# A change to a kernel

A Trainium2 kernel in raw Bass. Each change is traced through the code before it is run; then its result is given, and at the end why.

## The inputs

The reference program's inputs, by name, type and shape:

~~~text
L0_attn_h: float32 [32, 256, 128]
L0_attn_Wl: float32 [128, 128]
L0_attn_Wr: float32 [128, 128]
L0_attn_att_l: float32 [1, 16]
L0_attn_att_r: float32 [1, 16]
L0_attn_Wf: float32 [128, 128]
L0_attn_ln_gamma: float32 [128]
L0_attn_ln_beta: float32 [128]
L0_ffn_w_gate: float32 [352, 128]
L0_ffn_w_up: float32 [352, 128]
L0_ffn_w_down: float32 [128, 352]
L1_attn_Wqkv_w: float32 [384, 128]
L1_attn_Wqkv_b: float32 [384]
L1_attn_out_w: float32 [128, 128]
L1_attn_out_b: float32 [128]
L1_attn_distance_decay: float32 [1]
L1_ffn_wg: float32 [8, 128]
L1_ffn_bg: float32 [8]
L1_ffn_Wgate: float32 [8, 512, 128]
L1_ffn_Wup: float32 [8, 512, 128]
L1_ffn_Wdown: float32 [8, 128, 512]
~~~

## The kernel

This version passes the check below. Parts that the changes do not touch are left out, as marked.

~~~python
import concourse.bass as bass
from concourse import mybir
from contextlib import ExitStack
F32 = mybir.dt.float32
BF16 = mybir.dt.bfloat16
I32 = mybir.dt.int32
U32 = mybir.dt.uint32
ALU = mybir.AluOpType
ACT = mybir.ActivationFunctionType
X = mybir.AxisListType.X
P = 128
LN_EPS = 1e-5
BANK = 512
class Count:
    def __init__(self, sem):
        self.sem, self.base, self.n, self.per, self.rounds, self.it = sem, 0, 0, 0, 0, None
    def mark(self, ins):
        ins.then_inc(self.sem, 1)
        self.n += 1
    def enter(self, it, per, rounds):
        self.base, self.n, self.it, self.per, self.rounds = self.base + self.n, 0, it, per, rounds
    def leave(self):
        assert self.n == self.per, (self.sem, self.n, self.per)
        self.base, self.n, self.it = self.base + self.per * self.rounds, 0, None
    def value(self):
        v = self.base + self.n
        return v if self.it is None else self.it * self.per + v
def build(nc, h, w_lr_t, att, wf_t, ln_gamma, ln_beta, w_gate_up, w_down, w_qkv_t, qk_bias, v_bias,
          w_out_t, out_bias, distance_decay, wg_t, bg, w_gate_t, w_up_t, w_down_t, out, stage=99, dbg=None):
    TOK, D = h.shape
    NT = TOK // P
    NB = NT // 2
    S = 2 * P
    H0, HD0 = 8, 16
    H1, HD1 = 16, 8
    FI = w_down.shape[1]
    BLK = 16
# ... lines 38 to 41 left out
    with ctx:
        def sb(name, shape, dt=F32):
            return ctx.enter_context(nc.sbuf_tensor(name, shape, dt))
        def sem(name):
            return ctx.enter_context(nc.semaphore(name))
        bank = [ctx.enter_context(nc.psum_tensor(f"bank{i}", [P, BANK], F32)) for i in range(8)]
        x = sb("x", [P, NT * D])
        y = sb("y", [P, (NT + 2) * D])
        ident = sb("ident", [P, P])
# ... lines 51 to 58 left out
        def ln_finish(dve, done, var_ready, std_ready, n, mean=mean, rstd=rstd):
            dve.wait_ge(done.sem, done.value())
# ... lines 61 to 63 left out
            dve.wait_ge(done.sem, done.value())
            done.mark(dve.tensor_scalar(mean[:, :], ln_a[:, :], 0.5, None, ALU.mult))
            done.mark(dve.scalar_tensor_tensor(ln_b[:, :], ln_b[:, :], 0.25, ln_b[:, :], ALU.mult, ALU.mult))
            dve.wait_ge(done.sem, done.value())
            dve.scalar_tensor_tensor(ln_a[:, :], rstd[:, :], 1.0 / D, ln_b[:, :], ALU.mult,
                                     ALU.add).then_inc(var_ready, 1)
            dve.wait_ge(std_ready, n)
            done.mark(dve.reciprocal(rstd[:, :], ln_b[:, :]))
            dve.wait_ge(done.sem, done.value())
        def ln_sqrt(act, var_ready, std_ready, n):
            act.wait_ge(var_ready, n)
            act.activation(ln_b[:, :], ln_a[:, :], ACT.Sqrt, bias=eps[:, 0:1]).then_inc(std_ready, 1)
# ... lines 76 to 78 left out
        def sb0(name, shape, dt=F32):
            return l0.enter_context(nc.sbuf_tensor(name, shape, dt))
# ... lines 81 to 88 left out
        DC = -(-FI // P)
# ... lines 90 to 99 left out
        XCH = 4 if NT % 8 == 0 else 1
# ... lines 101 to 109 left out
        def fp4_steps(dve, done, src, amax, scale, inv, t1, t2, dst, nblk, last=None):
            s3, a3, b3, o3 = (v.rearrange("p (n k) -> p n k", k=BLK) for v in (src, t1, t2, dst))
            done.mark(dve.tensor_reduce(amax, s3, X, ALU.max, apply_absolute_value=True))
            dve.wait_ge(done.sem, done.value())
            done.mark(dve.tensor_scalar(scale, amax, 1.0 / 6.0, 1e-12, ALU.mult, ALU.max))
            dve.wait_ge(done.sem, done.value())
            done.mark(dve.reciprocal(inv, scale))
            dve.wait_ge(done.sem, done.value())
            done.mark(dve.tensor_scalar(inv, inv, 1.0 - 2.0 ** -22, None, ALU.mult))
            dve.wait_ge(done.sem, done.value())
            done.mark(dve.tensor_tensor(a3, s3, inv.unsqueeze(2).broadcast_to((P, nblk, BLK)), ALU.mult))
            dve.wait_ge(done.sem, done.value())
            done.mark(dve.tensor_scalar(t2.bitcast(I32), t1.bitcast(I32), 0x7F800000, None, ALU.bitwise_and))
            dve.wait_ge(done.sem, done.value())
            done.mark(dve.tensor_scalar(t2, t2, 1.0, 1.5 * 2.0 ** 22, ALU.max, ALU.mult))
            dve.wait_ge(done.sem, done.value())
            done.mark(dve.tensor_tensor(t1, t1, t2, ALU.add))
            dve.wait_ge(done.sem, done.value())
            done.mark(dve.tensor_tensor(t1, t1, t2, ALU.subtract))
            dve.wait_ge(done.sem, done.value())
            done.mark(dve.tensor_tensor(o3, a3, scale.unsqueeze(2).broadcast_to((P, nblk, BLK)), ALU.mult))
        with nc.Block() as block:
            @block.sync
            def _(sp):
# ... lines 134 to 138 left out
                step = NT // XCH
# ... lines 140 to 144 left out
                sp.dma_start(att_sb[:, :], att.broadcast_to((P, 2 * D))).then_inc(w_loaded, 16)
                sp.dma_start(wf[:, :], wf_t).then_inc(w_loaded, 16)
                sp.dma_start(gamma[:, :], ln_gamma.broadcast_to((P, D))).then_inc(w_loaded, 16)
                sp.dma_start(beta[:, :], ln_beta.broadcast_to((P, D))).then_inc(w_loaded, 16)
                sp.wait_ge(w_loaded, 80)
            @block.gpsimd
            def _(pool):
                pool.memset(w_nat[:, (GUT - 1) * D:GUT * D], 0.0).then_inc(pad_zeroed, 1)
                pool.memset(ident[:, :], 0.0).then_inc(ident_zeroed, 1)
# ... lines 154 to 159 left out
            def _(dve):
# ... lines 161 to 163 left out
                step = NT // XCH
# ... lines 165 to 174 left out
            def _(act):
                act.wait_ge(consts_ready, 3)
                for c in range(3):
                    act.wait_ge(wT_ready, c + 1)
                    if c < 2:
                        act.activation(wgu[:, c * 3 * P:(c + 1) * 3 * P], bank[c][:, 0:3 * P],
                                       ACT.Copy).then_inc(wT_copied, 1)
                    else:
                        act.activation(wdn[:, 0:(DC - 1) * D], bank[2][:, 0:(DC - 1) * D], ACT.Copy)
                        act.activation(wdn[0:DR, (DC - 1) * D:DC * D], bank[2][0:DR, (DC - 1) * D:DC * D],
                                       ACT.Copy).then_inc(wT_copied, 1)
                ln_sqrt(act, var_ready, std_ready, 1)
            @block.tensor
            def _(pe):
# ... lines 189 to 200 left out
        RU = 4 if NB % 4 == 0 else 2
        RDS = NB // RU
        xn = [sb0(f"xn{j}", [P, S]) for j in range(RU)]
# ... lines 204 to 209 left out
        def norm_tiles(dve, t0, dst, src=None, mu=None, rs=None):
            src, mu, rs = src or x, mu or mean, rs or rstd
            for k in range(2):
                ins = dve.tensor_scalar(dst[:, k * D:(k + 1) * D], src[:, bass.ds((t0 + k) * D, D)],
                                        mu[:, bass.ds(t0 + k, 1)], rs[:, bass.ds(t0 + k, 1)],
                                        ALU.subtract, ALU.mult)
            return ins
        with nc.Block() as block:
            @block.vector
            def _(dve):
                dve.sem_inc(scored, 1)
                with dve.Fori(0, RDS) as it:
                    for j in range(RU):
                        norm_tiles(dve, (it * RU + j) * 2, xn[j]).then_inc(xn_ready, 1)
# ... lines 224 to 227 left out
                    for j in range(RU):
                        dve.wait_ge(weighted, it * RU + j + 1)
                        dve.tensor_reduce(s_all[:, bass.ds((it * RU + j) * 4 * H0, 4 * H0)],
                                          ff[j][:, :].rearrange("p (g k) -> p g k", k=HD0), X,
                                          ALU.add).then_inc(scored, 1)
            @block.gpsimd
            def _(pool):
# ... lines 235 to 241 left out
            def _(act):
                act.sem_inc(ff_ready, 1)
                with act.Fori(0, RDS) as it:
                    for j in range(RU):
                        act.wait_ge(xnT_ready, it * RU + j + 1)
                        act.activation(xnT[j][:, :], bank[j][:, 0:S], ACT.Copy).then_inc(xnT_copied, 1)
                    for j in range(RU):
# ... lines 249 to 253 left out
                        act.activation(ff[j][:, :], bank[4 + j][:, :], ACT.Copy).then_inc(ff_ready, 1)
            @block.tensor
            def _(pe):
# ... lines 257 to 270 left out
        CH = min(P, NB * H0)
# ... lines 272 to 291 left out
        with nc.Block() as block:
            @block.tensor
            def _(pe):
# ... lines 295 to 308 left out
            def _(dve):
# ... lines 310 to 312 left out
                for c in range(NCH):
                    ins = dve.tensor_reduce(mx[0:CH, c:c + 1], bank[c][0:CH, 0:S], X, ALU.max)
                smx.mark(ins)
                dve.wait_ge(smx.sem, smx.value())
# ... lines 317 to 321 left out
                dve.wait_ge(smx.sem, smx.value())
                for k in range(2):
                    smx.mark(dve.tensor_tensor(tiles(srm[:, :])[:, :, k, :], s_v[:, :, k, 1, :], by_batch(m_bc[:, :]), ALU.subtract))
                for k in range(2):
                    smx.mark(dve.tensor_tensor(tiles(rowmax[:, :])[:, :, k, :], s_v[:, :, k, 0, :], by_batch(m_bc[:, :]), ALU.add))
                dve.wait_ge(smx.sem, smx.value())
                for k in range(2):
                    smx.mark(dve.tensor_tensor(tiles(a_all[:, :])[:, :, k, :], s_v[:, :, k, 0, :], by_batch(m_bc[:, :]), ALU.add))
                dve.wait_ge(smx.sem, smx.value())
                smx.mark(dve.tensor_tensor(a_all[:, :], a_all[:, :], rowmax[:, :], ALU.subtract))
                dve.wait_ge(z_ready, 1)
                smx.mark(dve.tensor_copy(den[:, :], bank[5][:, 0:HT]))
                dve.wait_ge(smx.sem, smx.value())
                smx.mark(dve.tensor_tensor(by_batch(z_all[:, :]), tiles(den[:, :])[:, :, 0, :], tiles(den[:, :])[:, :, 1, :], ALU.add))
                dve.wait_ge(smx.sem, smx.value())
# ... lines 337 to 339 left out
                dve.wait_ge(smx.sem, smx.value())
                smx.mark(dve.reciprocal(den[:, :], den[:, :]))
                dve.wait_ge(smx.sem, smx.value())
                smx.mark(dve.tensor_tensor(w_all[:, :], a_all[:, :], den[:, :], ALU.mult))
            @block.scalar
            def _(act):
# ... lines 346 to 351 left out
        mean2 = sb0("mean2", [P, NT])
        rstd2 = sb0("rstd2", [P, NT])
# ... lines 354 to 357 left out
        with nc.Block() as block:
            @block.gpsimd
            def _(pool):
                with pool.Fori(0, RDS) as it:
                    pool.wait_ge(ctx_ready, it * RU + 1)
                    for j in range(RU):
                        n = it * RU + j
                        pool.tensor_tensor(ef[j][:, :].rearrange("p (g k) -> p g k", k=HD0),
                                           y[:, bass.ds(n * S, S)].rearrange("p (g k) -> p g k", k=HD0),
                                           e_all[:, bass.ds(n * 2 * H0, 2 * H0)].unsqueeze(2).broadcast_to((P, 2 * H0, HD0)),
                                           ALU.mult).then_inc(ef_ready, 1)
            @block.tensor
            def _(pe):
                pe.sem_inc(ctx_ready, 1)
                with pe.Fori(0, RDS) as it:
# ... lines 373 to 379 left out
                    for j in range(RU):
                        pe.wait_ge(hsa_ready, it * RU + j + 1)
                        for k in range(2):
                            mm = pe.transpose(bank[4 + j][:, k * P:(k + 1) * P], hsa[j][:, k * D:(k + 1) * D], ident[:, :])
# ... lines 384 to 391 left out
            def _(act):
                with act.Fori(0, RDS) as it:
                    for j in range(RU):
                        act.wait_ge(hsaT_ready, it * RU + j + 1)
                        act.activation(ff[j][:, S:2 * S], bank[4 + j][:, 0:S], ACT.Copy).then_inc(hsaT_copied, 1)
                ln_sqrt(act, var_ready, std_ready, 2)
            @block.vector
            def _(dve):
                dve.sem_inc(att_sum, 1)
                with dve.Fori(0, RDS) as it:
                    stat2.enter(it, 2 * RU, RDS)
                    for j in range(RU):
                        norm_tiles(dve, (it * RU + j) * 2, xn[j]).then_inc(xn_again, 1)
                    for j in range(RU):
                        n = it * RU + j
                        dve.wait_ge(ctx_ready, n + 2)
                        for k in range(2):
                            ins = dve.tensor_tensor(hsa[j][:, k * D:(k + 1) * D].rearrange("p (h c) -> p h c", h=H0),
                                                    bank[j][:, 0:D].rearrange("p (h c) -> p h c", h=H0),
                                                    w_all[:, bass.ds((n * 2 + k) * H0, H0)].unsqueeze(2)
                                                    .broadcast_to((P, H0, HD0)), ALU.mult)
                        ins.then_inc(hsa_ready, 1)
                    for j in range(RU):
                        n = it * RU + j
                        dve.wait_ge(fh_ready, n + 1)
                        dve.wait_ge(xn_again, n + 1)
                        dve.tensor_tensor(y[:, bass.ds(n * S, S)], bank[4 + j][:, S:2 * S], xn[j][:, :],
                                          ALU.add).then_inc(att_sum, 1)
                    for j in range(RU):
                        n = it * RU + j
                        dve.wait_ge(att_sum, n + 2)
                        for k in range(2):
                            stat2.mark(dve.bn_stats(stats[:, bass.ds((n * 2 + k) * 6, 6)],
                                                    y[:, bass.ds((n * 2 + k) * D, D)]))
                stat2.leave()
                ln_finish(dve, stat2, var_ready, std_ready, 2, mean2, rstd2)
        if stage == 1:
            dsem = sem("dsem")
            with nc.Block() as block:
                @block.sync
                def _(sp):
                    sp.dma_start(out.rearrange("(t p) d -> p t d", p=P), y[:, 0:NT * D].rearrange("p (t d) -> p t d", d=D)).then_inc(dsem, 16)
                    sp.wait_ge(dsem, 16)
            l0.close()
            return
# ... lines 437 to 465 stand in the diff
                lambda: dve.reciprocal(inv, scale),
                lambda: dve.tensor_scalar(inv, inv, 1.0 - 2.0 ** -22, None, ALU.mult),
                lambda: dve.tensor_tensor(a3, s3, inv.unsqueeze(2).broadcast_to((P, nblk, BLK)), ALU.mult),
                lambda: dve.tensor_scalar(t2.bitcast(I32), t1.bitcast(I32), 0x7F800000, None, ALU.bitwise_and),
# ... lines 470 to 607 stand in the diff
                @block.sync
                def _(sp):
                    sp.dma_start(out.rearrange("(t p) d -> p t d", p=P), x[:, :].rearrange("p (t d) -> p t d", d=D)).then_inc(dsem, 16)
                    sp.wait_ge(dsem, 16)
            l0.close()
            return
        l0.close()
        RG = TOK + P
        TILES = (2 * TOK + NE * (P - 1)) // P
        TAIL = -(-(TILES - 4 * NB) // 4)
        TT = 4 * (NB + TAIL)
        DUMMY = NE * RG
        x_rows = nc.dram_tensor("moe_x_rows", [DUMMY + P, D], F32).ap()
        y_rows = nc.dram_tensor("moe_y_rows", [TT * P, D], F32).ap()
        parts_dram = nc.dram_tensor("qk_parts", [2, D, 3, 2, S], BF16).ap()
        wgm = sb("wgm", [P, NE * HID])
        wum = sb("wum", [P, NE * HID])
        wdm = sb("wdm", [P, NE * HID])
        wqkv = sb("wqkv", [P, 3 * D])
        wo = sb("wo", [P, D])
        qkb = sb("qkb", [P, 2])
        vb = sb("vb", [P, D])
        ob = sb("ob", [P, D])
        wgt = sb("wgt", [P, NE])
        bgb = sb("bgb", [P, NE])
        dd = sb("dd", [P, 1])
        decay = sb("decay", [P, 2 * S])
        w1 = sb("w1", [P, NT])
        w2 = sb("w2", [P, NT])
        slot1 = sb("slot1", [P, NT], U32)
        slot2 = sb("slot2", [P, NT], U32)
        table = sb("table", [P, 2 * TT], I32)
        back1 = sb("back1", [P, NT], U32)
        back2 = sb("back2", [P, NT], U32)
        w1_loaded = [sem(f"l1_loaded{i}") for i in range(2)]
        rt = ExitStack()
        def sbr(name, shape, dt=F32):
            return rt.enter_context(nc.sbuf_tensor(name, shape, dt))
        xnR = [sbr(f"xnR{j}", [P, S]) for j in range(RU)]
        xnR_in = [sbr(f"xnR_in{j}", [P, S]) for j in range(RU)]
        tri = sbr("tri", [P, P])
        zero_tile = sbr("zero_tile", [P, D])
        NL = NT * NE
# ... lines 651 to 659 left out
        m1, m2, mu_ = sbr("m1", [P, NT]), sbr("m2", [P, NT]), sbr("mu_", [P, NT])
# ... lines 661 to 668 left out
        et, first, trow, tcol = (sbr(f"tt{i}", [P, TT]) for i in range(4))
        slotf = sbr("slotf", [P, NT])
# ... lines 671 to 678 left out
        with nc.Block() as block:
            @block.sync
            def _(sp):
                for dst, src in ((wqkv[:, :], w_qkv_t), (wo[:, :], w_out_t), (qkb[:, :], qk_bias),
                                 (vb[:, :], v_bias.broadcast_to((P, D))), (ob[:, :], out_bias.broadcast_to((P, D))),
                                 (wgt[:, :], wg_t), (bgb[:, :], bg.broadcast_to((P, NE))),
                                 (dd[:, :], distance_decay.broadcast_to((P, 1)))):
                    sp.dma_start(dst, src).then_inc(w1_loaded[0], 16)
                for dst, src in ((wgm, w_gate_t), (wum, w_up_t), (wdm, w_down_t)):
                    flat = src.rearrange("p e n -> p (e n)") if len(src.shape) == 3 else src.rearrange("p e c n -> p (e c n)")
                    sp.dma_start(dst[:, :], flat).then_inc(w1_loaded[1], 16)
# ... lines 690 to 694 left out
            def _(pool):
# ... lines 696 to 701 left out
                pool.memset(y[:, NT * D:(NT + 2) * D], 0.0).then_inc(iotas, 1)
# ... lines 703 to 707 left out
                for t in range(NT):
                    for s in (slot1, slot2):
                        pool.indirect_dma_start(x_rows[:, :], bass.IndirectOffsetOnAxis(ap=s[:, t:t + 1], axis=0),
                                                y[:, t * D:(t + 1) * D], None).then_inc(scattered, 16)
                for e in range(NE):
                    pool.indirect_dma_start(x_rows[:, :], bass.IndirectOffsetOnAxis(ap=padrow_i[:, e:e + 1], axis=0),
                                            zero_tile[:, :], None).then_inc(pads_done, 16)
                pool.wait_ge(scattered, 32 * NT)
                pool.wait_ge(pads_done, 16 * NE)
            @block.scalar
            def _(act):
                with act.Fori(0, RDS) as it:
                    for j in range(RU):
                        act.wait_ge(rxT_ready, it * RU + j + 1)
                        act.activation(xnR[j][:, :], bank[j][:, 0:S], ACT.Copy).then_inc(rxT_copied, 1)
                act.wait_ge(rt_c.sem, DIST_AT)
                act.activation(decay[:, :], dist[:, :], ACT.Exp, scale=-1.0).then_inc(dec_exp, 1)
# ... lines 725 to 727 left out
            def _(pe):
# ... lines 729 to 749 left out
            def _(dve):
# ... lines 751 to 756 left out
                dve.sem_inc(lg_done, 1)
                with dve.Fori(0, RDS) as it:
                    for j in range(RU):
                        n = it * RU + j
                        norm_tiles(dve, n * 2, xnR_in[j])
                        norm_tiles(dve, n * 2, y[:, bass.ds(n * S, S)]).then_inc(rx_ready, 1)
                    for j in range(RU):
                        n = it * RU + j
                        dve.wait_ge(lg_ready, n + 1)
                        dve.tensor_tensor(by_e(lg[:, bass.ds(n * 2 * NE, 2 * NE)]), by_e(bank[4 + j][:, 0:2 * NE]),
                                          over_t(bgb[:, :], 2), ALU.add).then_inc(lg_done, 1)
                c = rt_c
                def then(*ins):
                    for i in ins:
                        c.mark(i)
                    dve.wait_ge(c.sem, c.value())
# ... lines 773 to 782 left out
                dve.wait_ge(lg_done, NB + 1)
# ... lines 784 to 806 left out
                src, dst, s = cumA, cumB, 1
                while s < NT:
# ... lines 809 to 811 left out
                    src, dst, s = dst, src, 2 * s
# ... lines 813 to 827 left out
                dve.sem_inc(route_done, 1)
                then(dve.tensor_copy(tl[:, :], cnt_i[:, :]))
                src, dst, s = tl, ctA, 1
                while s < NE:
                    then(dve.tensor_copy(dst[:, 0:s], src[:, 0:s]),
                         dve.tensor_tensor(dst[:, s:NE], src[:, s:NE], src[:, 0:NE - s], ALU.add))
                    src, dst, s = dst, (ctB if dst is ctA else ctA), 2 * s
# ... lines 835 to 854 left out
        if stage == 25:
            dsem = sem("dsem")
            dbg2 = sb("dbg2", [P, D])
            with nc.Block() as block:
                @block.vector
                def _(dve):
# ... lines 861 to 864 left out
                def _(sp):
# ... lines 866 to 922 left out
        with nc.Block() as block:
            @block.sync
            def _(sp):
                def load_rows(i, t):
                    row = sp.value_load(table[0:1, bass.ds(t, 1)], min_val=0, max_val=DUMMY)
                    sp.dma_start(xr[i][:, :], x_rows[bass.ds(row, P), :]).then_inc(x_in[i], 16)
                def store_rows(i, t):
                    sp.dma_start(y_rows[bass.ds(t * P, P), :], yr[i][:, :]).then_inc(y_out, 16)
                def stack(k, j):
                    sp.wait_ge(parts_done, k + 1)
                    sp.sem_inc(sp_passed, 1)
                    sp.dma_start(parts_dram[j].rearrange("p a s n -> p (a s n)"), qkp[:, :]).then_inc(parts_out, 16)
                    sp.wait_ge(parts_out, (k + 1) * 16)
                    sp.sem_inc(sp_passed, 1)
# ... lines 937 to 941 left out
                sp.sem_inc(y_out, 16)
# ... lines 943 to 946 left out
                with sp.Fori(0, NITM) as it:
                    for j in range(2):
                        n = it * 2 + j
                        sp.wait_ge(scores, n * UNITS + 1)
                        sp.sem_inc(sp_passed, 1)
                        stack(n + 1, 1 - j)
                        for i in range(4):
                            sp.wait_ge(misc_full, n * NM + 3 + MISC_OPS.index(f"xT{i}") + 1)
                            sp.sem_inc(sp_passed, 1)
                            load_rows(i, n * 4 + 4 + i)
                            sp.wait_ge(misc_free, n * NM + 3 + MISC_OPS.index(f"y{i}") + 1)
                            sp.sem_inc(sp_passed, 1)
# ... lines 959 to 968 left out
                sp.wait_ge(stacked, (NB + 1) * 16 * 2 * len(PAIRS))
            @block.tensor
            def _(pe):
                def full(ins):
                    ins.then_inc(misc_full, 1)
# ... lines 974 to 1005 left out
                pe.sem_inc(scores, 1)
                pe.sem_inc(turned, EARLY)
                pe.sem_inc(pv, 2)
# ... lines 1009 to 1091 left out
            def _(act):
                def evacuate(op, i, m):
                    dst = {"nT": (nT[:, :], misc[:, 0:S]), "xT": (xrT[:, :], misc[:, 0:P]), "hT": (hT[:, :], misc[:, :]),
                           "aT": (atT[:, :], misc[:, 0:S])}[op]
                    act.wait_ge(misc_full, m + 1)
                    act.activation(dst[0], dst[1], ACT.Copy).then_inc(misc_free, 1)
                def split(k):
# ... lines 1099 to 1101 left out
                    act.activation(qkp[:, 0:2 * S], qk[:, :], ACT.Copy).then_inc(part1, 1)
                    act.wait_ge(rest1, k + 1)
                    act.activation(qkp[:, 2 * S:4 * S], qk[:, :], ACT.Copy).then_inc(part2, 1)
                def tanh(t):
                    act.wait_ge(gu_full, t + 1)
                    act.activation(hh[:, :], G_BANK[:, :], ACT.Tanh, scale=0.5).then_inc(tanh_done, 1)
                act.sem_inc(exped, EARLY)
                act.sem_inc(ot_done, 2)
                evacuate("nT", 0, 0)
                split(0)
                with act.Fori(0, NITM) as it:
                    for j in range(2):
                        n = it * 2 + j
                        for s in range(SLOTS):
# ... lines 1116 to 1121 left out
                            if 2 <= s < UNITS + 2:
# ... lines 1123 to 1125 left out
                                act.activation(pt[u % (2 * HG)][:, :], T_BANK[u % 2][:, :], ACT.Exp, scale=-1.0).then_inc(exped, 1)
                            if s == 3:
                                split(n + 1)
                            if s >= 7 and (s - 7) % HG == 0 and (s - 7) // HG < NHG:
# ... lines 1130 to 1132 left out
                                act.activation(ot[g % 2][:, :], O_BANK[:, (g % 2) * S:(g % 2 + 1) * S], ACT.Copy).then_inc(ot_done, 1)
# ... lines 1134 to 1143 left out
            def _(dve):
                def qk_out(k, m):
# ... lines 1146 to 1148 left out
                    dve.tensor_tensor(qk[:, :].rearrange("p (s n) -> p s n", s=2), misc[:, :].rearrange("p (s n) -> p s n", s=2),
                                      qkb[:, :].unsqueeze(2).broadcast_to((P, 2, S)), ALU.add).then_inc(misc_free, 1)
                    dve.wait_ge(misc_free, m + 1)
                    dve.sem_inc(qk_ready, 1)
                def v_out(j, m):
                    dve.wait_ge(misc_full, m + 1)
                    for c in range(2):
                        ins = dve.tensor_tensor(va3(j)[:, c, :, 0:HD1], misc[:, c * D:(c + 1) * D].rearrange("p (h w) -> p h w", w=HD1),
                                                vb[:, :].rearrange("p (h w) -> p h w", w=HD1), ALU.add)
                    ins.then_inc(misc_free, 1)
                def norm_next(n):
                    dve.tensor_copy(nin[:, :], y[:, bass.ds(n * S, S)]).then_inc(n_copied, 1)
                def hidden(t):
                    dve.wait_ge(tanh_done, t + 1)
                    dve.scalar_tensor_tensor(hh[:, :], hh[:, :], 1.0, G_BANK[:, :], ALU.add, ALU.mult).then_inc(h_half, 1)
                    dve.wait_ge(h_half, t + 1)
                    dve.scalar_tensor_tensor(hh[:, :], hh[:, :], 0.5, U_BANK[:, :], ALU.mult, ALU.mult).then_inc(h_done, 1)
# ... lines 1166 to 1169 left out
                dve.sem_inc(scored_max, EARLY)
                dve.sem_inc(h_done, 1)
# ... lines 1172 to 1179 left out
                with dve.Fori(0, NITM) as it:
                    for j in range(2):
# ... lines 1182 to 1184 left out
                        for s in range(SLOTS):
                            if s < UNITS:
                                dve.wait_ge(scores, n * UNITS + s + 2)
                                dve.wait_ge(turned, n * UNITS + s - 3 + EARLY)
                                dve.sem_inc(dve_passed, 1)
                                for i in range(QT):
                                    q = (s % 4) * QT + i
                                    ins = dve.tensor_tensor_reduce(sc[s % 4][:, i * S:(i + 1) * S], S_BANK[s % 2][:, i * S:(i + 1) * S],
                                                                   decay[:, i * S:(i + 1) * S], 1.0, -3.0e38,
                                                                   ALU.mult, ALU.max, rmx[:, q:q + 1])
                                ins.then_inc(scored_max, 1)
# ... lines 1196 to 1198 left out
                            for op in SLOT_OPS.get(s, []):
# ... lines 1200 to 1216 left out
                                elif op == "pr":
                                    dve.wait_ge(misc_full, m + 1)
                                    dve.wait_ge(ob_added, n + 1)
                                    dve.tensor_tensor(x[:, bass.ds(n * S, S)], x[:, bass.ds(n * S, S)], misc[:, 0:S],
                                                      ALU.add).then_inc(misc_free, 1)
# ... lines 1222 to 1229 left out
            def _(pool):
                def rest(k):
                    pool.wait_ge(part1, k + 1)
                    pool.tensor_tensor(qk[:, :], qk[:, :], qkp[:, 0:2 * S], ALU.subtract).then_inc(rest1, 1)
                    pool.wait_ge(part2, k + 1)
                    pool.tensor_tensor(qkp[:, 4 * S:6 * S], qk[:, :], qkp[:, 2 * S:4 * S], ALU.subtract).then_inc(parts_done, 1)
                pool.sem_inc(subbed, EARLY)
# ... lines 1237 to 1239 left out
                with pool.Fori(0, NITM) as it:
                    for j in range(2):
                        n = it * 2 + j
                        v = x[:, bass.ds(n * S, S)].rearrange("p (k d) -> p k d", d=D)
                        pool.tensor_tensor(v, v, ob[:, :].unsqueeze(1).broadcast_to((P, 2, D)), ALU.add).then_inc(ob_added, 1)
                        for s in range(UNITS):
                            pool.wait_ge(scored_max, n * UNITS + s + 1 + EARLY)
                            pool.sem_inc(pool_passed, 1)
                            for i in range(QT):
                                q = (s % 4) * QT + i
                                ins = pool.tensor_scalar(sc[s % 4][:, i * S:(i + 1) * S], sc[s % 4][:, i * S:(i + 1) * S],
# ... lines 1251 to 1261 left out
        with nc.Block() as block:
            @block.gpsimd
            def _(pool):
# ... lines 1265 to 1271 left out
            def _(dve):
# ... lines 1273 to 1279 left out
            def _(sp):
# ... lines 1281 to 1317 left out
def kernel(**inputs):
# ... lines 1319 to 1325 left out
    for name in _INS:
        a = _np.ascontiguousarray(laid[name])
        arrays[f"in_{name}_dram"] = a
        args.append(nc.dram_tensor(f"in_{name}_dram", a.shape, _mybir.dt.from_np(a.dtype), kind="ExternalInput").ap())
# ... lines 1330 to 1334 left out
~~~

## The check

Each version is built for the chip and then run in the instruction-level simulator with its race detector on. The run must end, and the outputs must be finite and agree with the reference within bounds. A version can fail by a data race, a semaphore race, a deadlock, NaN or inf, wrong values, a read of memory that it has not written, or a refusal by the build. The simulator fills memory that was never written with NaN and refuses most reads of bytes that still belong to an earlier tile. The race detector takes semaphore waits and drains, with what follows from them, as order. Queue order serves between TensorE's matmuls and transposes, except in the row-tile case below; on another engine it does not order a compute instruction's write after an earlier compute instruction's read, whatever the distance. It also counts as data races, when nothing orders them, two engines on one PSUM bank and 32-partition quadrant, reads included; two matmuls from different row tiles of one tiling mode into one bank and quadrant; and two Pool instructions in which different Q7 cores both read or both write the same 16 partitions, the cores being counted from each operand's start partition. A wait on an engine's compute instruction covers its earlier compute instructions. Most reads of SBUF or PSUM bytes last written under another tensor's name are refused, padding included.

## Change 1, to the kernel above

~~~diff
--- before.py
+++ after.py
@@ -437,29 +437,33 @@
         HB = 2 * FI
         FU = 2
         FRD = NB // FU
-        qa, qs, qi, q1, q2, xqT, sg, hq, hqT, ly = ([] for _ in range(10))
+        assert FRD > 2
+        qa, qs, qi, q1, q2, xa, xs, xi, x1, x2, xqT, sg, hq, hqT, ly = ([] for _ in range(15))
         for j in range(FU):
-            qa.append(sb0(f"q_amax{j}", [P, HB // BLK]))
-            qs.append(sb0(f"q_scale{j}", [P, HB // BLK]))
-            qi.append(sb0(f"q_inv{j}", [P, HB // BLK]))
-            q1.append(sb0(f"q_t1{j}", [P, HB]))
-            q2.append(sb0(f"q_t2{j}", [P, HB]))
+            for amax, scale, inv, t1, t2, cols, of in ((xa, xs, xi, x1, x2, S, "x"), (qa, qs, qi, q1, q2, HB, "h")):
+                amax.append(sb0(f"q{of}_amax{j}", [P, cols // BLK]))
+                scale.append(sb0(f"q{of}_scale{j}", [P, cols // BLK]))
+                inv.append(sb0(f"q{of}_inv{j}", [P, cols // BLK]))
+                t1.append(sb0(f"q{of}_t1{j}", [P, cols]))
+                t2.append(sb0(f"q{of}_t2{j}", [P, cols]))
             xqT.append(sb0(f"xqT{j}", [P, S]))
+            sg.append(sb0(f"sg{j}", [P, HB]))
             hq.append(sb0(f"hq{j}", [P, HB]))
             hqT.append(sb0(f"hqT{j}", [P, 2 * DC * P]))
             ly.append(sb0(f"ly{j}", [P, S]))
+        mr2 = sb0("mr2", [P, NT])
         fx_added, fh_added = sem("f_x_added"), sem("f_h_added")
         fx_quant, fh_quant, fx_sub, fh_sub = sem("f_x_quant"), sem("f_h_quant"), sem("f_x_sub"), sem("f_h_sub")
         xqT_ready, xqT_copied, gu_ready, silu_ready = sem("f_xqT_ready"), sem("f_xqT_copied"), sem("f_gu_ready"), sem("f_silu")
         hqT_ready, hqT_copied, ffn_ready = sem("f_hqT_ready"), sem("f_hqT_copied"), sem("f_ffn_ready")
-        ly_ready, ly_scaled, ly_done = sem("f_ly_ready"), sem("f_ly_scaled"), sem("f_ly_done")
+        mr2_ready, ly_ready, ly_scaled, ly_done = sem("f_mr2"), sem("f_ly_ready"), sem("f_ly_scaled"), sem("f_ly_done")
+        ly_added, hidden_ready = sem("f_ly_added"), sem("f_hidden")
         ffn = Count(sem("f_dve"))
-        FSTEPS = FU * (1 + 8 + 1 + 8 + 2 + 2)
-        def fp4_part(dve, done, j, src, cols):
+        FA, FB, FC = FU * (1 + 1 + 8), FU * (1 + 8), FU * 2
+        def fp4_part(dve, src, cols, amax, scale, inv, t1, t2):
             nblk = cols // BLK
-            s3, a3 = (v.rearrange("p (n k) -> p n k", k=BLK) for v in (src, q1[j][:, 0:cols]))
-            t1, t2 = q1[j][:, 0:cols], q2[j][:, 0:cols]
-            amax, scale, inv = qa[j][:, 0:nblk], qs[j][:, 0:nblk], qi[j][:, 0:nblk]
+            s3, a3 = (v.rearrange("p (n k) -> p n k", k=BLK) for v in (src, t1[:, :]))
+            t1, t2, amax, scale, inv = (v[:, :] for v in (t1, t2, amax, scale, inv))
             return [
                 lambda: dve.tensor_reduce(amax, s3, X, ALU.max, apply_absolute_value=True),
                 lambda: dve.tensor_scalar(scale, amax, 1.0 / 6.0, 1e-12, ALU.mult, ALU.max),
@@ -470,138 +474,178 @@
                 lambda: dve.tensor_scalar(t2, t2, 1.0, 1.5 * 2.0 ** 22, ALU.max, ALU.mult),
                 lambda: dve.tensor_tensor(t1, t1, t2, ALU.add),
             ]
-        def fp4_finish(pool, j, n, dst, cols, added, sub, quant):
+        def fp4_finish(pool, n, dst, cols, t1, t2, scale, added, sub, quant):
             nblk = cols // BLK
             pool.wait_ge(added, n + 1)
-            pool.tensor_tensor(q1[j][:, 0:cols], q1[j][:, 0:cols], q2[j][:, 0:cols], ALU.subtract).then_inc(sub, 1)
+            pool.tensor_tensor(t1[:, :], t1[:, :], t2[:, :], ALU.subtract).then_inc(sub, 1)
             pool.wait_ge(sub, n + 1)
             pool.tensor_tensor(dst.rearrange("p (n k) -> p n k", k=BLK),
-                               q1[j][:, 0:cols].rearrange("p (n k) -> p n k", k=BLK),
-                               qs[j][:, 0:nblk].unsqueeze(2).broadcast_to((P, nblk, BLK)), ALU.mult).then_inc(quant, 1)
+                               t1[:, :].rearrange("p (n k) -> p n k", k=BLK),
+                               scale[:, :].unsqueeze(2).broadcast_to((P, nblk, BLK)), ALU.mult).then_inc(quant, 1)
         with nc.Block() as block:
             @block.vector
             def _(dve):
-                ffn.mark(dve.nop())
-                with dve.Fori(0, FRD) as it:
-                    ffn.enter(it, FSTEPS, FRD)
-                    for j in range(FU):
-                        n = it * FU + j
-                        dve.wait_ge(xqT_copied, it * FU + 1)
-                        ffn.mark(norm_tiles(dve, n * 2, xn[j]))
+                def interleave(steps):
+                    for step in zip(*steps):
+                        dve.wait_ge(ffn.sem, ffn.value())
+                        for f in step:
+                            ffn.mark(f())
                     dve.wait_ge(ffn.sem, ffn.value())
-                    for step in zip(*[fp4_part(dve, ffn, j, xn[j][:, :], S) for j in range(FU)]):
-                        dve.wait_ge(ffn.sem, ffn.value())
+                def stage_a(r, first=False):
+                    if not first:
+                        dve.wait_ge(xqT_copied, r * FU)
                         for j in range(FU):
-                            ffn.mark(step[j]())
-                    dve.wait_ge(ffn.sem, ffn.value())
+                            n = r * FU - FU + j
+                            dve.wait_ge(ly_done, n + 1)
+                            ffn.mark(dve.tensor_tensor(x[:, bass.ds(n * S, S)], x[:, bass.ds(n * S, S)], ly[j][:, :], ALU.add))
+                    for j in range(FU):
+                        ffn.mark(norm_tiles(dve, (r * FU + j) * 2, xn[j]))
+                    interleave([fp4_part(dve, xn[j][:, :], S, xa[j], xs[j], xi[j], x1[j], x2[j]) for j in range(FU)])
                     dve.sem_inc(fx_added, FU)
-                    for j in range(FU):
-                        n = it * FU + j
-                        dve.wait_ge(ly_done, it * FU + 1)
-                        ffn.mark(norm_tiles(dve, n * 2, ly[j], y, mean2, rstd2))
-                    dve.wait_ge(ffn.sem, ffn.value())
-                    dve.sem_inc(ly_ready, FU)
-                    for j in range(FU):
-                        n = it * FU + j
-                        dve.wait_ge(silu_ready, n + 1)
-                        for k in range(2):
-                            ins = dve.tensor_tensor(hq[j][:, k * FI:(k + 1) * FI], hq[j][:, k * FI:(k + 1) * FI],
+                    if not first:
+                        dve.sem_inc(ly_added, FU)
+                def stage_b(r):
+                    for j in range(FU):
+                        dve.wait_ge(silu_ready, r * FU + j + 1)
+                        for k in range(2):
+                            ins = dve.tensor_tensor(hq[j][:, k * FI:(k + 1) * FI], sg[j][:, k * FI:(k + 1) * FI],
                                                     bank[4 * j + 2 * k + 1][:, 0:FI], ALU.mult)
                         ffn.mark(ins)
-                    dve.wait_ge(fx_quant, (it + 1) * FU)
-                    for step in zip(*[fp4_part(dve, ffn, j, hq[j][:, :], HB) for j in range(FU)]):
-                        dve.wait_ge(ffn.sem, ffn.value())
-                        for j in range(FU):
-                            ffn.mark(step[j]())
                     dve.wait_ge(ffn.sem, ffn.value())
+                    dve.sem_inc(hidden_ready, FU)
+                    interleave([fp4_part(dve, hq[j][:, :], HB, qa[j], qs[j], qi[j], q1[j], q2[j]) for j in range(FU)])
                     dve.sem_inc(fh_added, FU)
-                    for j in range(FU):
-                        n = it * FU + j
-                        dve.wait_ge(ly_done, n + 2)
-                        ffn.mark(dve.tensor_tensor(x[:, bass.ds(n * S, S)], x[:, bass.ds(n * S, S)], ly[j][:, :], ALU.add))
-                    for j in range(FU):
-                        n = it * FU + j
+                def stage_c(r):
+                    for j in range(FU):
+                        n = r * FU + j
                         dve.wait_ge(ffn_ready, n + 1)
-                        dve.wait_ge(ffn.sem, ffn.value())
-                        ffn.mark(dve.tensor_tensor(x[:, bass.ds(n * S, S)], x[:, bass.ds(n * S, S)],
-                                                   bank[4 * j][:, 0:S], ALU.add))
-                        dve.wait_ge(ffn.sem, ffn.value())
+                        v = x[:, bass.ds(n * S, S)].rearrange("p (k d) -> p k d", d=D)
+                        for k in range(2):
+                            ins = dve.tensor_tensor(v[:, k, :], v[:, k, :], bank[4 * j + 2 * k][:, DC * P:DC * P + D], ALU.add)
+                        ffn.mark(ins)
+                    dve.wait_ge(ffn.sem, ffn.value())
+                    for j in range(FU):
+                        n = r * FU + j
                         for k in range(2):
                             ins = dve.bn_stats(stats[:, bass.ds((n * 2 + k) * 6, 6)], x[:, bass.ds((n * 2 + k) * D, D)])
                         ffn.mark(ins)
+                dve.scalar_tensor_tensor(mr2[:, :], mean2[:, :], -1.0, rstd2[:, :], ALU.mult, ALU.mult).then_inc(mr2_ready, 1)
+                stage_a(0, first=True)
+                stage_a(1)
+                stage_b(0)
+                with dve.Fori(0, FRD - 2) as it:
+                    ffn.enter(it, FA + FB + FC, FRD - 2)
+                    stage_a(it + 2)
+                    stage_c(it)
+                    stage_b(it + 1)
                 ffn.leave()
+                for j in range(FU):
+                    n = NB - FU + j
+                    dve.wait_ge(ly_done, n + 1)
+                    ffn.mark(dve.tensor_tensor(x[:, n * S:(n + 1) * S], x[:, n * S:(n + 1) * S], ly[j][:, :], ALU.add))
+                stage_c(FRD - 2)
+                stage_b(FRD - 1)
+                stage_c(FRD - 1)
                 ln_finish(dve, ffn, var_ready, std_ready, 3)
             @block.gpsimd
             def _(pool):
-                pool.sem_inc(ly_done, 1)
-                with pool.Fori(0, FRD) as it:
-                    for j in range(FU):
-                        n = it * FU + j
-                        fp4_finish(pool, j, n, xn[j][:, :], S, fx_added, fx_sub, fx_quant)
-                    for j in range(FU):
-                        n = it * FU + j
+                def tokens(r):
+                    for j in range(FU):
+                        fp4_finish(pool, r * FU + j, xn[j][:, :], S, x1[j], x2[j], xs[j], fx_added, fx_sub, fx_quant)
+                    for j in range(FU):
+                        n = r * FU + j
                         pool.wait_ge(ly_ready, n + 1)
                         v = ly[j][:, :].rearrange("p (k d) -> p k d", d=D)
                         pool.tensor_tensor(v, v, gamma[:, :].unsqueeze(1).broadcast_to((P, 2, D)), ALU.mult).then_inc(ly_scaled, 1)
                         pool.wait_ge(ly_scaled, n + 1)
                         pool.tensor_tensor(v, v, beta[:, :].unsqueeze(1).broadcast_to((P, 2, D)), ALU.add).then_inc(ly_done, 1)
-                    for j in range(FU):
-                        n = it * FU + j
-                        fp4_finish(pool, j, n, hq[j][:, :], HB, fh_added, fh_sub, fh_quant)
+                def hidden(r):
+                    for j in range(FU):
+                        fp4_finish(pool, r * FU + j, hq[j][:, :], HB, q1[j], q2[j], qs[j], fh_added, fh_sub, fh_quant)
+                tokens(0)
+                with pool.Fori(0, FRD - 1) as it:
+                    tokens(it + 1)
+                    hidden(it)
+                hidden(FRD - 1)
             @block.scalar
             def _(act):
-                act.sem_inc(xqT_copied, 1)
-                with act.Fori(0, FRD) as it:
-                    for j in range(FU):
-                        act.wait_ge(xqT_ready, it * FU + j + 1)
-                        act.activation(xqT[j][:, :], bank[4 * j][:, 0:S], ACT.Copy).then_inc(xqT_copied, 1)
-                    for j in range(FU):
-                        act.wait_ge(gu_ready, it * FU + j + 1)
-                        for k in range(2):
-                            ins = act.activation(hq[j][:, k * FI:(k + 1) * FI], bank[4 * j + 2 * k][:, 0:FI], ACT.Silu)
+                def tokens(r, first=False):
+                    if not first:
+                        act.wait_ge(ly_added, r * FU)
+                    for j in range(FU):
+                        for k in range(2):
+                            t = (r * FU + j) * 2 + k
+                            ins = act.activation(ly[j][:, k * D:(k + 1) * D], y[:, bass.ds(t * D, D)], ACT.Identity,
+                                                 bias=mr2[:, bass.ds(t, 1)], scale=rstd2[:, bass.ds(t, 1)])
+                        ins.then_inc(ly_ready, 1)
+                    for j in range(FU):
+                        act.wait_ge(xqT_ready, r * FU + j + 1)
+                        for k in range(2):
+                            ins = act.activation(xqT[j][:, k * P:(k + 1) * P], bank[4 * j + 2 * k][:, 0:P], ACT.Copy)
+                        ins.then_inc(xqT_copied, 1)
+                    for j in range(FU):
+                        act.wait_ge(gu_ready, r * FU + j + 1)
+                        for k in range(2):
+                            ins = act.activation(sg[j][:, k * FI:(k + 1) * FI], bank[4 * j + 2 * k][:, 0:FI], ACT.Silu)
                         ins.then_inc(silu_ready, 1)
-                    for j in range(FU):
-                        act.wait_ge(hqT_ready, it * FU + j + 1)
-                        for k in range(2):
-                            b = bank[4 * j + 2 * k + 1]
+                def hidden(r):
+                    for j in range(FU):
+                        act.wait_ge(hqT_ready, r * FU + j + 1)
+                        for k in range(2):
+                            b = bank[4 * j + 2 * k]
                             o = k * DC * P
                             act.activation(hqT[j][:, o:o + (DC - 1) * P], b[:, 0:(DC - 1) * P], ACT.Copy)
                             ins = act.activation(hqT[j][0:DR, o + (DC - 1) * P:o + DC * P], b[0:DR, (DC - 1) * P:DC * P], ACT.Copy)
                         ins.then_inc(hqT_copied, 1)
+                act.wait_ge(mr2_ready, 1)
+                tokens(0, first=True)
+                with act.Fori(0, FRD - 1) as it:
+                    tokens(it + 1)
+                    hidden(it)
+                hidden(FRD - 1)
                 ln_sqrt(act, var_ready, std_ready, 3)
             @block.tensor
             def _(pe):
-                with pe.Fori(0, FRD) as it:
-                    pe.wait_ge(ffn.sem, it * FSTEPS + 1)
-                    for j in range(FU):
-                        pe.wait_ge(fx_quant, it * FU + j + 1)
-                        for k in range(2):
-                            mm = pe.transpose(bank[4 * j][:, k * P:(k + 1) * P], xn[j][:, k * D:(k + 1) * D], ident[:, :])
+                def tokens(r, first=False):
+                    for j in range(FU):
+                        pe.wait_ge(fx_quant, r * FU + j + 1)
+                        for k in range(2):
+                            mm = pe.transpose(bank[4 * j + 2 * k][:, 0:P], xn[j][:, k * D:(k + 1) * D], ident[:, :])
                         mm.then_inc(xqT_ready, 1)
-                    for j in range(FU):
-                        pe.wait_ge(xqT_copied, it * FU + j + 2)
+                    if not first:
+                        pe.wait_ge(hidden_ready, r * FU)
+                    for j in range(FU):
+                        pe.wait_ge(xqT_copied, r * FU + j + 1)
                         for k in range(2):
                             for g in range(2):
                                 mm = pe.matmul(bank[4 * j + 2 * k + g][:, 0:FI], xqT[j][:, k * P:(k + 1) * P],
                                                wgu[:, g * FI:(g + 1) * FI], start=True, stop=True)
                         mm.then_inc(gu_ready, 1)
-                    for j in range(FU):
-                        pe.wait_ge(fh_quant, it * FU + j + 1)
+                def hidden(r, last=False):
+                    if not last:
+                        pe.wait_ge(silu_ready, (r + 2) * FU)
+                    for j in range(FU):
+                        pe.wait_ge(fh_quant, r * FU + j + 1)
                         for k in range(2):
                             for c in range(DC):
                                 m = P if c < DC - 1 else DR
-                                mm = pe.transpose(bank[4 * j + 2 * k + 1][0:m, c * P:(c + 1) * P],
+                                mm = pe.transpose(bank[4 * j + 2 * k][0:m, c * P:(c + 1) * P],
                                                   hq[j][:, k * FI + c * P:k * FI + c * P + m], ident[:, :])
                         mm.then_inc(hqT_ready, 1)
                     for j in range(FU):
-                        pe.wait_ge(hqT_copied, it * FU + j + 1)
+                        pe.wait_ge(hqT_copied, r * FU + j + 1)
                         for k in range(2):
                             for c in range(DC):
                                 m = P if c < DC - 1 else DR
                                 o = (k * DC + c) * P
-                                mm = pe.matmul(bank[4 * j][:, k * D:(k + 1) * D], hqT[j][0:m, o:o + P],
+                                mm = pe.matmul(bank[4 * j + 2 * k][:, DC * P:DC * P + D], hqT[j][0:m, o:o + P],
                                                wdn[0:m, c * D:(c + 1) * D], start=(c == 0), stop=(c == DC - 1))
                         mm.then_inc(ffn_ready, 1)
+                tokens(0, first=True)
+                with pe.Fori(0, FRD - 1) as it:
+                    tokens(it + 1)
+                    hidden(it)
+                hidden(FRD - 1, last=True)
         if stage == 2:
             dsem = sem("dsem")
             with nc.Block() as block:
~~~

### Trace

1. The diff in order.
 - Buffers: new x-side scratch `xa..x2` (S columns) beside `qa..q2` (HB columns), plus `sg`, `mr2`. `FSTEPS` becomes `FA, FB, FC`.
 - Semaphores: new `mr2_ready`, `ly_added`, `hidden_ready`.
 - `fp4_part`/`fp4_finish`: take explicit scratch.
 - Vector: `stage_a`, `stage_b`, `stage_c`, software pipelined with prologue, `Fori(0, FRD - 2)` and epilogue.
 - Pool: `tokens`/`hidden` pipelined, and the `ly_done` pre-increment goes.
 - Scalar: now makes `ly` by Identity with `bias=mr2`, `scale=rstd2`; Silu goes to `sg`; hqT is read from bank 4j+2k.
 - Tensor: x transposes go to bank 4j+2k, hidden transposes to bank 4j+2k columns 0.., down product to columns DC*P..DC*P+D.

2. Constants. S=256 and NT*D tiles with two per S give D=128. `bank[2][:, 0:(DC-1)*D]` and wgu of 6P columns give 2*FI = 6P if exact, or less: GUT pads. The gate/up product needs FI ≤ 512. DC*P+D ≤ 512 requires DC ≤ 3, and `bank[c][:, 0:3*P]` for two c gives GUT=6 row tiles, so 2*FI ≤ 768 and FI ≤ 384, DC=3. Columns 384..511 fit one bank.

3. Vector count. `stage_a` not first: 2 adds, 2 norms, 8 steps of 2 marks = 20 = FA (FU*10). `fp4_part` has 8 lambdas: reduce, scale, reciprocal, inv, a3, bitand, max/mult, add. `stage_b`: 2 + 16 = 18 = FB. `stage_c`: 2 + 2 = 4 = FC. Loop total 42 agrees with `ffn.enter(it, FA + FB + FC, FRD - 2)`. The prologue marks are 18+20+18=56, and `enter` moves base by n. The epilogue is straight-line, it=None after `leave`. `ffn.value()` for the loop start: it*42+56. Correct.

4. Norm ordering. `norm_tiles` in `stage_a` reads x after the add of round r-1. In loop trip `it`, r=it+2 adds to x round it+1, and normalises x round it+2: disjoint. `stage_c(it)` adds the down product to x round it, whose ly add came in `stage_a(it+1)`, an earlier trip or the prologue, waited by interleave. For the last rounds: ly adds for rounds 0..FRD-2 happen in `stage_a(1..FRD-1)`, and the epilogue adds round FRD-1. `stage_c` covers 0..FRD-3 in the loop, then FRD-2 and FRD-1. `stage_b` covers 0, 1..FRD-2, FRD-1. Complete.
 The epilogue ly add for FRD-1 precedes `stage_c(FRD-1)`, with waits in `stage_c(FRD-2)` between. Ordered.

5. xn[j] reuse. `stage_a(r)` writes xn[j] after `wait_ge(xqT_copied, r*FU)`. Increments: 2 per round, so r*FU means rounds 0..r-1 all copied. That follows the transposes, which follow Pool's quant. x1, x2 and xs are read by Pool before `fx_quant`, also covered. Does the Vector engine's wait for ACT's copy imply completion of the transposes? ACT waited `xqT_ready` from PE, PE waited `fx_quant`: a chain. Own writes of x1 by Vector are ordered by the ffn waits.
 For first rounds in `stage_a(0)` xn was last used in an earlier block; the block end separates.

6. ly chain. ACT `tokens(r)` writes ly[j] after `ly_added >= r*FU` when r≥1. `ly_added` rises by 2 in each `stage_a(r)`, r≥1, after adding round r-1. After `stage_a(r)` it equals 2r. Closed: wait r*FU matches exactly. The `sem_inc(ly_added)` follows interleave's wait on all marks, so completion is included.
 Pool waits `ly_ready, n+1`; ACT signals once per j. The ACT write before the last k is covered by the later instruction's signal. `ly_done, n+1` for round r-1 in `stage_a(r)`: Pool increments once per n. The `n` values n = r*FU-FU+j. Correct.
 Pool order: `tokens(it+1)` then `hidden(it)`.

7. Deadlock walk. V: a(0), a(1), b(0), then [a2, c0, b1], ... Pool: T0, [T1,H0], [T2,H1]. ACT: T0, [T1,H0], ... PE: T0, [T1,H0], ...
 - V a(0) posts fx_added=2. Pool T0 makes quant; PE transposes; ACT ly(0) after `mr2_ready`, copies xqT to 2. V a(1) waits `xqT_copied >= 2` and `ly_done` 1,2: Pool T0 needs ACT ly(0), first in ACT. Satisfied.
 - PE T0 gate/up waits `xqT_copied` 1,2; ACT Silu gives `silu_ready`=2. V b(0) waits silu 1,2, then `hidden_ready`=2.
 - PE T1 transposes wait `fx_quant` 3,4 from Pool T1, which needs `fx_added`=4 from a(1). Then `hidden_ready >= 2` (r=1): from b(0), after its multiply. PE T1 gate/up then runs; ACT T1 does the ly, copies, Silu → silu 4.
 - PE H0 waits `silu_ready >= (0+2)*2=4`: met by ACT T1. `fh_quant` 1 from Pool H0, after Pool T1, which needs `ly_ready` 3 from ACT T1, needing `ly_added >= 2` from a(1). Met.
 - V a(2) waits `xqT_copied >= 4` and `ly_done` 3,4: met by T1. V c(0) waits `ffn_ready` 1,2: PE H0, ACT H0; neither needs V further, since b(0) already posted `fh_added`. V b(1) waits silu 3,4: done.
 - PE T2 waits hidden_ready ≥ 4 from b(1), which follows c(0). Met.
 - Last: PE T(FRD-1), H(FRD-2) waits silu ≥ FRD*2, met; H(FRD-1) last. V tail: `ly_done` for FRD-1 from Pool T(FRD-1), ACT `ly_added >= (FRD-1)*2` from a(FRD-1). c(FRD-2), b(FRD-1), c(FRD-1) are supplied in turn. No cycle.

8. PSUM even banks 4j+2k. Could T(r+1) transposes overwrite data V still needs?
 - PE T1 transposes into bank 4j+2k cols 0:128 after `fx_quant` 3. The bank held gate r=0, read by ACT Silu 0. Does `fx_quant>=3` imply Silu 0 finished? Pool T1 sub needs only `fx_added`=4 from V a(1), which waited `xqT_copied` 2 and `ly_done` 2, not silu. ACT then does Silu 0 after gate/up 0. Pool fp4_finish for n=2 precedes Pool's `ly_ready` 3 wait, so it supplies no silu order.
 PE has issued gate/up 0 in order, but nothing makes PE wait for Silu 0 before T1's transposes. The waits in between are `fx_quant`, 3 and 4 only; `hidden_ready` comes after the transposes, and `silu_ready` only in `hidden`.

9. Is the gap really open for r=1? Trace what signals reach `fx_quant`=3: Pool T1 ← Pool T0 (ly_scaled, `ly_ready` 1,2 of ACT) and V a(1) ← `xqT_copied` ≥ 2, ACT copies. ACT's Silu 0 is issued after those copies. V `b(0)` waits for silu but comes after `fx_added` of a(1). So no path from Silu 0 to the T1 transposes.
 For r≥2: PE T(r) follows PE H(r-2), which waits `silu_ready >= r*FU`, meaning rounds 0..r-1. That closes it, and the wait there shows which order is needed: T1 has no preceding `hidden`.

10. Later trips on the even banks. T(r+1) transposes versus V `stage_c(r-1)` reading cols DC*P..: `fx_quant` for round r+1 needs `fx_added` from a(r+1), which in V precedes c(r-1). So PE T(r+1), after its own H(r-1), writes bank 4j+2k cols 0:128 while V `stage_c(r-1)` reads cols 384:512 of the same bank and quadrants. For r=1: PE order T1, H0, T2; V order a(2), c(0). T2 transposes wait `fx_quant` 5, whose source is a(2), before c(0). `ffn_ready` 1,2 lets c(0) start just as PE goes on to T2's transposes. Nothing orders these two engines on bank 0. The Trainium skill's PSUM page says two engines on one bank × quadrant collide even at disjoint columns. `hidden_ready` sits after the transposes, so it protects the gate/up writes and not these transposes.

11. Remaining places. Odd banks: gate/up r+1 waits `hidden_ready` for V's up read; closed. hq: V b(r) writes hq after c(r-1)'s `ffn_ready`, so its transposes are past. sg: Silu(r) overwrites sg after `gu_ready`, behind `hidden_ready >= r*FU`; closed. `mr2` = -mean2*rstd2, signalled before ACT reads; its inputs come from the previous block. `hqT` and `xqT` reuse in ACT: hqT copy r waits `hqT_ready`, behind PE's earlier matmuls; xqT the same. The added SBUF is about 2*(3*S*4 + HB*4) bytes, roughly 10 KiB with `sg` 6 KiB; the total cannot be formed from the printed lines.

12. Weighing. The arithmetic and the semaphore counts hold, and no deadlock appears. PSUM orders are missing: T1's transposes against Silu 0 (same bytes, columns 0:128), and T(r+1)'s transposes against `stage_c(r-1)` (same bank, disjoint columns). The second recurs every trip, and no path of waits covers it. The forecast is a race report on PSUM banks 0, 2, 4, 6.

Verdict before the run: it fails with a data race (chance of passing: 6 in 100).

### Result

The version failed with a data race.

~~~text
PsumBankConflict: PSUM bank conflict (core 0): PE WRITE(bank0) and the earlier Activation READ(bank0) both use PSUM bank 0, partitions 0-31, and nothing orders them: the earlier instruction is Activation instruction #145 and engine PE is only synchronized with Activation instructions through #144.
Prior Instruction I-1788 : ACT Activation wait:S[f_gu_ready]>=1 out=[dt.float32@sg0_set:[[704, 128], [1, 352]]] in=[dt.float32@bank0_set:[[512, 128], [1, 352]], 0, 1, 0] func=ActivationFunctionType.Silu 
Current Instruction I-1939 :  PE Matmult wait:S[f_x_quant]>=R[PE_tmp_1936] out=[dt.float32@bank0_set:[[512, 128], [1, 128]]] in=[dt.float32@ident_set:[[128, 128], [1, 128]], dt.float32@xn0_set:[[256, 128], [1, 128]]] start_tensor_calc=True stop_tensor_calc=True is_transpose=True tile_size=(128, 128) tile_position=(0, 0) 
~~~

## Trying a fix

Steps 8 and 9 found this: I-1939, PE's `fx_quant`-gated transpose, writes bank 0 while Activation #145, Silu I-1788, reads it; PE is synchronized only through #144. Step 10's `stage_c` conflict needs mending too. Moving the `hidden_ready` wait before the transposes supplies both orders.

~~~diff
--- before.py
+++ after.py
@@ -608,4 +608,6 @@
             def _(pe):
                 def tokens(r, first=False):
+                    if not first:
+                        pe.wait_ge(hidden_ready, r * FU)
                     for j in range(FU):
                         pe.wait_ge(fx_quant, r * FU + j + 1)
@@ -613,6 +615,4 @@
                             mm = pe.transpose(bank[4 * j + 2 * k][:, 0:P], xn[j][:, k * D:(k + 1) * D], ident[:, :])
                         mm.then_inc(xqT_ready, 1)
-                    if not first:
-                        pe.wait_ge(hidden_ready, r * FU)
                     for j in range(FU):
                         pe.wait_ge(xqT_copied, r * FU + j + 1)
~~~

`hidden_ready >= r * FU` follows `stage_b(r - 1)`, which waited for Silu of round r-1 and comes after the completed reads of `stage_c(r - 2)`. Both conflicts close on all four even banks. The new risk is a cycle, but `stage_b(r - 1)` needs only Silu of round r-1 and `hidden(r - 2)`, both issued before T(r). No count or buffer changes, so a pass is likely unless a further fault was hidden. Chance of passing: 90 in 100.

The patched version passed the check.

The pass bears out the missing order against Silu. The `stage_c` pair was never reported, and its order was not tested alone; the patched version was not run on a chip. The move adds more order than needed: the x transposes give up overlap with `stage_b`'s multiplies and `stage_c`'s `bn_stats`. The forecast's "needs only" is false: `stage_a(r)` comes first in Vector's queue, with waits on `xqT_copied` and `ly_done`. Both counts are met by `tokens(r - 1)` on the other engines, so no cycle follows.

## Why change 1 failed

The rule is in the message and in the Trainium skill's PSUM page: two engines on one bank and quadrant at once collide. Before the change `pe.wait_ge(ffn.sem, it * FSTEPS + 1)` held each trip's transposes until Vector had finished the previous trip, Silu's results and the bank reads included. A chip is exposed too, since the transpose also overwrites bytes the Silu reads; whether the timing overlaps was not run.

The trace in hindsight. Steps 8 and 9 decided it: "no path from Silu 0 to the T1 transposes". Step 10's second pair is ordered in the patched version by the earlier `hidden_ready` wait; no message shows that pair, so it stays a reading of the code.

Step 11 is false in "2*(3*S*4 + HB*4) bytes": only `x1` and `x2` are S wide, and the three others have 16 columns. Step 1's "`xa..x2` (S columns)" and "`qa..q2` (HB columns)" are false in the same way: only `x1`, `x2`, `q1` and `q2` have those widths. With FI 352 from the message, each j adds 2048 + 192 + 2816 = 5056 bytes, 10112 for both, plus `mr2`. The build went through, so space is settled. The mark counts 20, 18, 4 and 56 recount correctly.

To carry over. When a loop is software-pipelined and a wait sits in the later stage of the previous trip, check the first trip, where that stage has not run. Then list every other engine that may still read or write each reused PSUM bank and quadrant, disjoint columns included.
